# A change to a kernel

A Trainium2 kernel in raw Bass. Each change is traced through the code before it is run; then its result is given, and at the end why.

## The inputs

From the reference program:

~~~python
kernel_name = 'mk_xattn_seq_d4_seqx_r4_111c97'
~~~

The reference program's inputs, by name, type and shape:

~~~text
x: float32 [16, 256, 256]
ctx_1024: float32 [16, 77, 256]
mask_1x1xSxS_ik0: int32 [1, 1, 256, 256]
L0_xattn_mq_w: float32 [16, 256, 16]
L0_xattn_mq_b: float32 [16, 16]
L0_xattn_mk_w: float32 [16, 256, 16]
L0_xattn_mk_b: float32 [16, 16]
L0_xattn_mv_w: float32 [16, 256, 16]
L0_xattn_mv_b: float32 [16, 16]
L0_xattn_m_proj_w: float32 [256, 256]
L0_xattn_m_proj_b: float32 [256]
L0_xattn_cq_w: float32 [16, 256, 16]
L0_xattn_cq_b: float32 [16, 16]
L0_xattn_ck_w: float32 [16, 256, 16]
L0_xattn_ck_b: float32 [16, 16]
L0_xattn_cv_w: float32 [16, 256, 16]
L0_xattn_cv_b: float32 [16, 16]
L0_xattn_c_proj_w: float32 [256, 256]
L0_xattn_c_proj_b: float32 [256]
L0_xattn_f_w1: float32 [256, 1024]
L0_xattn_f_b1: float32 [1024]
L0_xattn_f_w2: float32 [1024, 256]
L0_xattn_f_b2: float32 [256]
L0_xattn_ln1_g: float32 [256]
L0_xattn_ln1_b: float32 [256]
L0_xattn_ln2_g: float32 [256]
L0_xattn_ln2_b: float32 [256]
L0_xattn_ln3_g: float32 [256]
L0_xattn_ln3_b: float32 [256]
L1_xattn_sa_wq: float32 [256, 256]
L1_xattn_sa_bq: float32 [256]
L1_xattn_sa_wk: float32 [256, 256]
L1_xattn_sa_bk: float32 [256]
L1_xattn_sa_wv: float32 [256, 256]
L1_xattn_sa_bv: float32 [256]
L1_xattn_sa_wo: float32 [256, 256]
L1_xattn_sa_bo: float32 [256]
L1_xattn_ca_wq: float32 [256, 256]
L1_xattn_ca_bq: float32 [256]
L1_xattn_ca_wk: float32 [256, 256]
L1_xattn_ca_bk: float32 [256]
L1_xattn_ca_wv: float32 [256, 256]
L1_xattn_ca_bv: float32 [256]
L1_xattn_ca_wo: float32 [256, 256]
L1_xattn_ca_bo: float32 [256]
L1_xattn_ln1_g: float32 [256]
L1_xattn_ln1_b: float32 [256]
L1_xattn_ln2_g: float32 [256]
L1_xattn_ln2_b: float32 [256]
L1_xattn_ln3_g: float32 [256]
L1_xattn_ln3_b: float32 [256]
L1_xattn_router_w: float32 [256, 8]
L1_xattn_router_b: float32 [8]
L1_xattn_e_w1: float32 [8, 256, 1024]
L1_xattn_e_b1: float32 [8, 1024]
L1_xattn_e_w2: float32 [8, 1024, 256]
L1_xattn_e_b2: float32 [8, 256]
L2_xattn_sa_wq: float32 [256, 256]
L2_xattn_sa_bq: float32 [256]
L2_xattn_sa_wk: float32 [256, 256]
L2_xattn_sa_bk: float32 [256]
L2_xattn_sa_wv: float32 [256, 256]
L2_xattn_sa_bv: float32 [256]
L2_xattn_sa_wo: float32 [256, 256]
L2_xattn_sa_bo: float32 [256]
L2_xattn_ca_wq: float32 [256, 256]
L2_xattn_ca_bq: float32 [256]
L2_xattn_ca_wk: float32 [256, 256]
L2_xattn_ca_bk: float32 [256]
L2_xattn_ca_wv: float32 [256, 256]
L2_xattn_ca_bv: float32 [256]
L2_xattn_ca_wo: float32 [256, 256]
L2_xattn_ca_bo: float32 [256]
L2_xattn_ff_w1: float32 [1024, 256]
L2_xattn_ff_b1: float32 [1024]
L2_xattn_ff_w2: float32 [256, 1024]
L2_xattn_ff_b2: float32 [256]
L2_xattn_ln1_g: float32 [256]
L2_xattn_ln1_b: float32 [256]
L2_xattn_ln2_g: float32 [256]
L2_xattn_ln2_b: float32 [256]
L2_xattn_ln3_g: float32 [256]
L2_xattn_ln3_b: float32 [256]
L3_xattn_Wq: float32 [256, 256]
L3_xattn_bq: float32 [256]
L3_xattn_Wk: float32 [256, 256]
L3_xattn_bk: float32 [256]
L3_xattn_Wv: float32 [256, 256]
L3_xattn_bv: float32 [256]
L3_xattn_Wo: float32 [256, 256]
L3_xattn_ln_gamma: float32 [256]
L3_xattn_ln_beta: float32 [256]
~~~

## The kernel

This version passes the check below. Parts that the changes do not touch are left out, as marked.

~~~python
from contextlib import ExitStack
import numpy as np
import concourse.bass as bass
import concourse.mybir as mybir
F32, BF16 = mybir.dt.float32, mybir.dt.bfloat16
I32, U32 = mybir.dt.int32, mybir.dt.uint32
ALU = mybir.AluOpType
ACT = mybir.ActivationFunctionType
AX = mybir.AxisListType
P = 128
B, S, D = 16, 256, 256
H, HD = 16, 16
C = 77
FF, E = 1024, 8
LANES = 2
NB = 2 * LANES
TRIPS = B // NB
KT = D // P
FT = FF // P
QT = S // P
NPART = 3
STACK = 6 * HD
EPS = 1e-5
GROUP = S
UNROLL = 2
GROUPS = -(-(2 * B * S // GROUP + E) // UNROLL) * UNROLL
SW = 10.5
LEAD = 12.0
NEG = -float(2 ** 100)
SCALE = HD ** -0.5
class Token:
    def __init__(self, line, k, back=0):
        self.line, self.k, self.back = line, k, back
    @property
    def prev(self):
        return Token(self.line, self.k, 1)
class Late:
    def __init__(self):
        self.tokens = ()
class Line:
    def __init__(self, sem, step, ahead):
        self.sem, self.step, self.ahead, self.n = sem, step, ahead, 0
    def count(self):
        self.n += 1
        return Token(self, self.n)
class Loop:
    ENGINES = ("sync", "tensor", "scalar", "vector", "gpsimd")
    def __init__(self, nc, ctx, name, trips):
        self.nc, self.ctx, self.name, self.trips = nc, ctx, name, trips
        self.queue = {e: [] for e in self.ENGINES}
        self.before = []
        self.lines = {}
        self.owner = {}
        self.carrier = {e: ctx.enter_context(nc.semaphore(f"{name}_{e}_waits")) for e in self.ENGINES}
    def line(self, name, owner, step):
        if name not in self.lines:
            sem = self.ctx.enter_context(self.nc.semaphore(f"{self.name}_{name}"))
            self.lines[name] = Line(sem, step, not (owner == "gpsimd" and step == 16))
            self.owner[name] = owner
        return self.lines[name]
    def do(self, engine, emit):
        line = self.line(f"{engine}_done", engine, 1)
        self.queue[engine].append(("do", emit, line))
        return line.count()
    def quiet(self, engine, emit):
        self.queue[engine].append(("do", emit, None))
    def dma(self, engine, stream, emit):
        line = self.line(f"dma_{stream}", engine, 16)
        self.queue[engine].append(("do", emit, line))
        return line.count()
    def dma_ahead(self, stream, emit):
        name = f"dma_{stream}"
        if name not in self.lines:
            self.line(name, "gpsimd", 16).ahead = True
        line = self.lines[name]
        self.queue["gpsimd"].append(("next", emit, line))
        self.before.append(("next", emit, line))
        return line.count()
    def wait_ahead(self, token):
        self.queue["gpsimd"].append(("wait", (token,), True))
        self.before.append(("wait", token, None))
    def wait(self, engine, *tokens, alone=None):
        self.queue[engine].append(("wait", tokens, engine in ("sync", "gpsimd") if alone is None else alone))
    def emit(self, block):
        for engine in self.ENGINES:
            getter = {"sync": block.sync, "tensor": block.tensor, "scalar": block.scalar,
                      "vector": block.vector, "gpsimd": block.gpsimd}[engine]
            getter(lambda eng, engine=engine: self.run(engine, eng))
    def run(self, engine, eng):
# ... lines 90 to 99 left out
        with eng.Fori(0, self.trips) as i:
# ... lines 101 to 103 left out
            for kind, what, line in self.queue[engine]:
                if kind != "wait":
                    ins = what(following if kind == "next" else i)
                    if line is not None:
                        ins.then_inc(line.sem, line.step)
                    continue
                for t in flat(what):
                    assert t.line.ahead or not t.back
                    level = t.k + (t.line.n if t.line.ahead and not t.back else 0)
                    if seen.get(id(t.line), -1) >= level:
                        continue
# ... lines 115 to 121 left out
def flat(tokens):
    for t in tokens:
        if isinstance(t, Token):
            yield t
        elif isinstance(t, Late):
            yield from (x.prev for x in flat(t.tokens))
        else:
            yield from flat(t)
class Buffer:
    def __init__(self, ap):
        self.ap, self.ready, self.carried = ap, (), Late()
        self.free = (self.carried,)
    def written(self, *tokens):
        self.ready, self.free = tokens, ()
    def read(self, *tokens):
        self.free += tokens
    def close(self):
        self.carried.tokens = () if self.free == (self.carried,) else self.free
class View:
    def __init__(self, base, ap):
        self.base, self.ap = base, ap
    @property
    def free(self):
        return self.base.free
    @property
    def ready(self):
        return self.base.ready
    def written(self, *tokens):
        self.base.written(*tokens)
    def read(self, *tokens):
        self.base.read(*tokens)
class Ring:
    def __init__(self, aps):
        self.buffers, self.at = [Buffer(ap) for ap in aps], 0
    def next(self):
        self.at += 1
        return self.buffers[(self.at - 1) % len(self.buffers)]
def whole(handle):
    return handle[tuple(slice(None) for _ in handle.shape)]
class Work:
    def __init__(self, nc, ctx, name, loop, tiles, psum_of=None):
        self.nc, self.ctx, self.name, self.loop = nc, ctx, name, loop
        self.nt, self.t = tiles, tiles * P
        self.all = []
        if psum_of is not None:
            self.sc, self.pj = psum_of.sc, psum_of.pj
            self.pv = self.psum("pv", [1])
    def sb(self, name, shape, dt=F32):
        return whole(self.ctx.enter_context(self.nc.sbuf_tensor(f"{self.name}_{name}", shape, dt)))
    def buffer(self, name, shape, dt=F32):
        b = Buffer(self.sb(name, shape, dt))
        self.all.append(b)
        return b
    def ring(self, name, n, shape, dt=F32):
        r = Ring([self.sb(f"{name}{k}", shape, dt) for k in range(n)])
        self.all += r.buffers
        return r
    def psum(self, name, banks, width=512):
        r = Ring([whole(self.ctx.enter_context(self.nc.psum_tensor(f"{self.name}_{name}{k}", [P, b, width], F32)))
                  for k, b in enumerate(banks)])
        self.all += r.buffers
        return r
    def close(self):
        for b in self.all:
            b.close()
def take_turns(first, second, lead):
    ready = [[0.0, 0, first], [lead, 1, second]]
    tensor_free = 0.0
    while ready:
        ready.sort(key=lambda c: c[:2])
        try:
            held, latency = next(ready[0][2])
        except StopIteration:
            ready.pop(0)
            continue
        tensor_free = max(tensor_free, ready[0][0]) + held
        ready[0][0] = tensor_free + latency
def lane(steps, w, first):
    for b in range(first, NB, LANES):
        yield from steps(w, b)
def to_features(w, x, scale=None, bias=None):
    nc, loop = w.nc, w.loop
    dst = w.xt.next()
    loop.wait("scalar", dst.free)
    puts = []
    for b in range(w.nt // QT):
        bank = w.pj.next()
        loop.wait("tensor", bank.free, x.ready)
        for k in range(KT):
            for q in range(QT):
                turned = loop.do("tensor", lambda i, b=b, k=k, q=q, bank=bank: nc.tensor.transpose(
                    bank.ap[:, 0, k * S + q * P:k * S + (q + 1) * P], x.ap[:, QT * b + q, k * P:(k + 1) * P], w.identf))
        x.read(turned)
        loop.wait("scalar", turned)
        if scale is None:
            put = loop.do("scalar", lambda i, b=b, bank=bank: nc.scalar.activation(
                dst.ap[:, :, b * S:(b + 1) * S], bank.ap[:, 0, :].rearrange("p (k t) -> p k t", k=KT), ACT.Copy))
        else:
            for k in range(KT):
                put = loop.do("scalar", lambda i, b=b, k=k, bank=bank: nc.scalar.activation(
                    dst.ap[:, k, b * S:(b + 1) * S], bank.ap[:, 0, k * S:(k + 1) * S], ACT.Identity,
                    bias=bias[:, k:k + 1], scale=scale[:, k:k + 1]))
        bank.free = (put,)
        puts.append(put)
    dst.written(*puts)
    return dst
def normalise(w, x, out):
    nc, loop = w.nc, w.loop
# ... lines 230 to 232 left out
        got = loop.do("vector", lambda i, t=t: nc.vector.bn_stats(st.ap[:, t, :], x.ap[:, t, :]))
    loop.wait("vector", got, mv.free, alone=True)
    for t in range(w.nt):
        got = loop.do("vector", lambda i, t=t: nc.vector.bn_aggr(mv.ap[:, t, :], st.ap[:, t, :]))
    st.free = (got,)
    loop.wait("gpsimd", got, rs.free)
    e = loop.do("gpsimd", lambda i: nc.gpsimd.tensor_scalar(rs.ap[:, 0, :], mv.ap[:, :, 1], EPS, None, ALU.add))
    loop.wait("gpsimd", e)
    r = loop.do("gpsimd", lambda i: nc.gpsimd.tensor_tensor(rs.ap[:, 1, :], rs.ap[:, 0, :], w.minus_half, ALU.pow))
    yield 0, 5.5
    loop.wait("vector", r, out.free)
    for t in range(w.nt):
        put = loop.do("vector", lambda i, t=t: nc.vector.tensor_scalar(
            out.ap[:, t, :], x.ap[:, t, :], mv.ap[:, t, 0:1], rs.ap[:, 1, t:t + 1], ALU.subtract, ALU.mult))
    x.read(put)
    mv.free = rs.free = (put,)
    out.written(put)
    yield 0, 1.5
def gain_and_shift(w, x, g, b):
    nc, loop = w.nc, w.loop
    over = lambda row: row.unsqueeze(1).broadcast_to([P, w.nt, D])
    loop.wait("gpsimd", x.ready, x.free)
    m = loop.do("gpsimd", lambda i: nc.gpsimd.tensor_tensor(x.ap, x.ap, over(g), ALU.mult))
    loop.wait("gpsimd", m)
    a = loop.do("gpsimd", lambda i: nc.gpsimd.tensor_tensor(x.ap, x.ap, over(b), ALU.add))
    x.written(a)
def project_parts(w, weight, bias, x, n, parts):
    nc, loop = w.nc, w.loop
    rest = w.rest
    loop.wait("scalar", parts.free)
    loop.wait("vector", rest.free)
    bank = w.pj.next()
    loop.wait("tensor", bank.free, x.ready)
    for m in range(KT):
        for k in range(KT):
            mm = loop.do("tensor", lambda i, k=k, m=m: nc.tensor.matmul(
                bank.ap[:, 0, m * n:(m + 1) * n], weight[:, k, m * P:(m + 1) * P], x.ap[:, k, 0:n],
                start=(k == 0), stop=(k == KT - 1)))
    x.read(mm)
    loop.wait("scalar", mm)
    for m in range(KT):
        p1 = loop.do("scalar", lambda i, m=m: nc.scalar.activation(
            parts.ap[:, 0, m, 0:n], bank.ap[:, 0, m * n:(m + 1) * n], ACT.Identity, bias=bias[:, m:m + 1]))
    loop.wait("vector", p1)
    for m in range(KT):
        r1 = loop.do("vector", lambda i, m=m: nc.vector.scalar_tensor_tensor(
            rest.ap[:, m, 0:n], bank.ap[:, 0, m * n:(m + 1) * n], bias[:, m:m + 1], parts.ap[:, 0, m, 0:n],
            ALU.add, ALU.subtract))
    bank.free = (r1,)
    loop.wait("scalar", r1)
    p2 = loop.do("scalar", lambda i: nc.scalar.activation(parts.ap[:, 1, :, 0:n], rest.ap[:, :, 0:n], ACT.Copy))
    loop.wait("vector", p2)
    p3 = loop.do("vector", lambda i: nc.vector.tensor_tensor(
        parts.ap[:, 2, :, 0:n], rest.ap[:, :, 0:n], parts.ap[:, 1, :, 0:n], ALU.subtract))
    rest.free = (p3,)
    parts.written(p3)
def send_parts(w, parts, scratch, n, name):
    nc, loop = w.nc, w.loop
    put_v = scratch.ap[:, 0:D * n].rearrange("s (m p t) -> m p s t", m=KT, p=P)
    loop.wait("sync", parts.ready, scratch.free)
    for m in range(KT):
        out = loop.dma("sync", f"{w.name}_{name}_out", lambda i, m=m: nc.sync.dma_start(
            put_v[m], parts.ap[:, :, m, 0:n]))
    parts.read(out)
    scratch.written(out)
def stack_parts(w, scratch, stacked, n, runs, name):
    nc, loop = w.nc, w.loop
    get_v = scratch.ap[:, 0:D * n].rearrange("s (d x) -> s d x", d=HD)
    loop.wait("sync", scratch.ready, stacked.free)
    for first, count, same in runs:
        rows = slice(first * HD, (first + count) * HD)
        if same is None:
            src = get_v[0:count]
        else:
            src = get_v[same:same + 1].broadcast_to([count, HD, H * n])
        back = loop.dma("sync", f"{w.name}_{name}_in", lambda i, rows=rows, src=src: nc.sync.dma_start(
            stacked.ap[rows].rearrange("r h t -> r (h t)"), src))
    scratch.free = (back,)
    stacked.written(back)
Q_RUNS = [(0, 3, 0), (3, 2, 1), (5, 1, 2)]
K_RUNS = [(0, 3, None), (3, 2, None), (5, 1, None)]
def project_values(w, weight, x, tiles, values):
    nc, loop = w.nc, w.loop
    bank = w.pj.next()
    loop.wait("tensor", bank.free, x.ready)
    for j, (at, keys) in enumerate(tiles):
        for k in range(KT):
            mm = loop.do("tensor", lambda i, j=j, at=at, keys=keys, k=k: nc.tensor.matmul(
                bank.ap[0:keys, 0, j * D:(j + 1) * D], x.ap[:, k, at:at + keys], weight[:, k, :],
                start=(k == 0), stop=(k == KT - 1)))
    x.read(mm)
    loop.wait("vector", values.free, mm)
    n, keys = len(tiles), tiles[0][1]
    put = loop.do("vector", lambda i: nc.vector.tensor_copy(
        values.ap[0:keys, 0:n, :, 0:HD],
        bank.ap[0:keys, 0, 0:n * D].rearrange("p (t h d) -> p t h d", h=H, d=HD)))
    bank.free = (put,)
    values.written(put)
def attend(w, qs, ks, values, n, causal, mask, heads_t, bv):
    nc, loop = w.nc, w.loop
    G = 2
    key_tiles = -(-n // P)
    maxima = w.maxima
    loop.wait("vector", maxima.free)
    def add_mask(ap, m):
        return loop.do("tensor", lambda i: nc.tensor.matmul(ap, w.identb, m, start=False, stop=True))
    def query_major(hp):
        bank = w.sc.next()
        loop.wait("tensor", bank.free, qs.ready, ks.ready)
        for j in range(G):
            h = G * hp + j
            off = 0
            for q in range(QT):
                m = P * (q + 1) if causal else n
                mm = loop.do("tensor", lambda i, j=j, h=h, q=q, m=m, off=off: nc.tensor.matmul(
                    bank.ap[:, j, off:off + m], qs.ap[0:STACK, h, q * P:(q + 1) * P],
                    ks.ap[0:STACK, h, 0:m], start=True, stop=(mask is None)))
                if mask is not None:
                    mo, mw = (off + q * P, P) if causal else (off, n)
                    mm = add_mask(bank.ap[:, j, mo:mo + mw], mask[0][:, q, :])
                off += m
        loop.wait("vector", mm)
        heads = slice(G * hp, G * (hp + 1))
        if causal:
            off = 0
            for q in range(QT):
                m = P * (q + 1)
                r = loop.do("vector", lambda i, q=q, m=m, off=off: nc.vector.tensor_reduce(
                    maxima.ap[:, q, heads], bank.ap[:, :, off:off + m], AX.X, ALU.max))
                off += m
        else:
            r = loop.do("vector", lambda i: nc.vector.tensor_reduce(
                maxima.ap[:, :, heads].rearrange("p q h -> p h q"),
                bank.ap[:, :, 0:QT * n].rearrange("p j (q n) -> p j q n", q=QT), AX.X, ALU.max))
        bank.free = (r,)
        return r
    def shift_rows(got_max):
        bank = w.pj.next()
        loop.wait("tensor", bank.free, got_max)
        for q in range(QT):
            tr = loop.do("tensor", lambda i, q=q: nc.tensor.transpose(
                bank.ap[0:H, 0, q * P:(q + 1) * P], maxima.ap[:, q, :], w.identf))
        maxima.free = (tr,)
        nm, rest = w.shift, w.rest.ap[0:H, 0, :]
        src = bank.ap[0:H, 0, 0:S]
        loop.wait("scalar", tr, nm.free)
        p1 = loop.do("scalar", lambda i: nc.scalar.mul(nm.ap[:, 0, :], src, -1.0))
        loop.wait("vector", p1, w.rest.free)
        r1 = loop.do("vector", lambda i: nc.vector.scalar_tensor_tensor(
            rest, src, -1.0, nm.ap[:, 0, :], ALU.mult, ALU.subtract))
        bank.free = (r1,)
        loop.wait("vector", r1)
        p2 = loop.do("vector", lambda i: nc.vector.tensor_copy(nm.ap[:, 1, :], rest))
        loop.wait("vector", p2)
        p3 = loop.do("vector", lambda i: nc.vector.tensor_tensor(nm.ap[:, 2, :], rest, nm.ap[:, 1, :], ALU.subtract))
        w.rest.free = (p3,)
        loop.wait("sync", p3, w.shift_dram.free)
        out = loop.dma("sync", f"{w.name}_shift_out", lambda i: nc.sync.dma_start(
            w.shift_dram.ap.rearrange("s h t -> h s t"), nm.ap))
        nm.free = (out,)
        loop.wait("sync", out)
        back = loop.dma("sync", f"{w.name}_shift_in", lambda i: nc.sync.dma_start(
            qs.ap[STACK:STACK + NPART, :, :], w.shift_dram.ap))
        w.shift_dram.free = (back,)
        return back
    spans = []
    width = 0
    for kt in range(key_tiles):
        q0 = kt * P if causal else 0
        spans.append((min(P, n - kt * P), q0, S - q0, width))
        width += S - q0
    rows = min(P, n)
    def key_major(g, shifted):
        pr = w.prob.next()
        for hp in range(2):
            bank = w.sc.next()
            loop.wait("tensor", bank.free, shifted)
            for j in range(G):
                h = 4 * g + G * hp + j
                for kt, (kn, q0, qn, at) in enumerate(spans):
                    mm = loop.do("tensor", lambda i, bank=bank, j=j, h=h, kt=kt, kn=kn, q0=q0, qn=qn, at=at: nc.tensor.matmul(
                        bank.ap[0:kn, j, at:at + qn], ks.ap[0:STACK + NPART, h, kt * P:kt * P + kn],
                        qs.ap[0:STACK + NPART, h, q0:q0 + qn], start=True, stop=(mask is None)))
                    if mask is not None:
                        mn = P if causal else qn
                        mm = add_mask(bank.ap[:, j, at:at + mn], mask[1][:, kt, :])
            loop.wait("scalar", mm, pr.free)
            ex = loop.do("scalar", lambda i, hp=hp, bank=bank: nc.scalar.activation(
                pr.ap[0:rows, G * hp:G * (hp + 1), 0:width], bank.ap[0:rows, :, 0:width], ACT.Exp, scale=SCALE))
            bank.free = (ex,)
        pr.written(ex)
        return pr, mm
    def weigh_values(g, pr, o_bank):
        loop.wait("tensor", pr.ready, values.ready, o_bank.free)
        base = (g % 2) * S
        for kt, (kn, q0, qn, at) in enumerate(spans):
            for j in range(4):
                mm = loop.do("tensor", lambda i, j=j, kt=kt, kn=kn, q0=q0, qn=qn, at=at: nc.tensor.matmul(
                    o_bank.ap[32 * j:32 * j + 32, 0, base + q0:base + S],
                    values.ap[0:kn, kt, 4 * g + j, :], pr.ap[0:kn, j, at:at + qn],
                    start=(kt == 0), stop=(kt == key_tiles - 1), tile_position=(0, 32 * j)))
        pr.free = (mm,)
        return mm
    for hp in range(H // G):
        got_max = query_major(hp)
        yield (1.0, 0.3) if n > P else (0.5, 0.4)
    shifted = shift_rows(got_max)
    yield 0.4, 6.5
    pending, raws = None, []
    for g in range(H // 4 + 1):
        if g < H // 4:
            pr, scored = key_major(g, shifted)
            yield (2.0, 0) if n > P else (0.9, 0.7)
        if pending is not None:
            if (g - 1) % 2 == 0:
                o_bank = w.pv.next()
            mm = weigh_values(g - 1, pending, o_bank)
            if (g - 1) % 2 == 1:
                raw = w.raw.next()
                loop.wait("vector", mm, raw.free)
                ev = loop.do("vector", lambda i, raw=raw, o_bank=o_bank: nc.vector.tensor_copy(
                    raw.ap, o_bank.ap[:, 0, :]))
                raw.written(ev)
                o_bank.free = (ev,)
                raws.append(raw)
            yield 0.8, 0
        pending = pr
    qs.free = ks.free = (scored,)
    values.free = (mm,)
    yield 0, 1
    normed = w.normed
    loop.wait("vector", normed.free)
    for q in range(QT):
# ... lines 466 to 474 left out
        rc = loop.do("vector", lambda i, q=q, per_head=per_head: nc.vector.reciprocal(
            w.recip[:, q, :], per_head[:, :, HD]))
        loop.wait("vector", rc)
        mu = loop.do("vector", lambda i, per_head=per_head, q=q: nc.vector.tensor_tensor(
            normed.ap[:, q, :].rearrange("p (h c) -> p h c", c=HD), per_head[:, :, 0:HD],
            w.recip[:, q, :].unsqueeze(2).broadcast_to([P, H, HD]), ALU.mult))
        bank.free = (mu,)
    for raw in raws:
        raw.free = (tr,)
# ... lines 484 to 486 left out
    for q in range(QT):
        for k in range(KT):
            tr = loop.do("tensor", lambda i, q=q, k=k, bank=bank: nc.tensor.transpose(
                bank.ap[:, 0, k * S + q * P:k * S + (q + 1) * P], normed.ap[:, q, k * P:(k + 1) * P], w.identf))
    normed.free = (tr,)
    loop.wait("scalar", tr, heads_t.free)
    for k in range(KT):
        put = loop.do("scalar", lambda i, k=k, bank=bank: nc.scalar.activation(
            heads_t.ap[:, k, :], bank.ap[:, 0, k * S:(k + 1) * S], ACT.Identity, bias=bv[:, k:k + 1]))
    bank.free = (put,)
    heads_t.written(put)
    yield 0.9, 1.3
def project_out(w, weight, heads_t, residual, x):
    nc, loop = w.nc, w.loop
    kt = heads_t.ap.shape[1]
    loop.wait("vector", residual.ready, x.free)
    for a in range(0, w.nt, 2):
# ... lines 504 to 514 left out
        bank.free = (put,)
    heads_t.read(mm)
    residual.read(put)
    x.written(put)
    yield 0.85 * kt, 0.3
def add_bias(w, x, row, out):
    nc, loop = w.nc, w.loop
    loop.wait("gpsimd", x.ready, out.free)
    put = loop.do("gpsimd", lambda i: nc.gpsimd.tensor_tensor(
        out.ap, x.ap, row.unsqueeze(1).broadcast_to([P, w.nt, D]), ALU.add))
    x.read(put)
    out.written(put)
def feed_forward(w, w1, b1, w2, xt, residual, x):
    nc, loop = w.nc, w.loop
    hid = w.hidden
    loop.wait("scalar", hid.free)
    for f0 in range(0, FT, 2):
        bank = w.pj.next()
        loop.wait("tensor", bank.free, xt.ready)
        for f in (f0, f0 + 1):
            for k in range(KT):
                mm = loop.do("tensor", lambda i, f=f, k=k, bank=bank: nc.tensor.matmul(
                    bank.ap[:, 0, (f % 2) * S:(f % 2 + 1) * S], w1[:, k, f * P:(f + 1) * P], xt.ap[:, k, :],
                    start=(k == 0), stop=(k == KT - 1)))
        loop.wait("scalar", mm)
        for f in (f0, f0 + 1):
            put = loop.do("scalar", lambda i, f=f, bank=bank: nc.scalar.activation(
                hid.ap[:, f, :], bank.ap[:, 0, (f % 2) * S:(f % 2 + 1) * S], ACT.Relu, bias=b1[:, f:f + 1]))
        bank.free = (put,)
        yield 1.7, 0
    xt.read(mm)
    hid.written(put)
    yield from project_out(w, w2, hid, residual, x)
def route(w, rw, rb, xt, pick):
    nc, loop = w.nc, w.loop
# ... lines 550 to 552 left out
    for t in range(w.nt):
        for k in range(KT):
            mm = loop.do("tensor", lambda i, t=t, k=k: nc.tensor.matmul(
                bank.ap[:, 0, t * E:(t + 1) * E], xt.ap[:, k, t * P:(t + 1) * P], rw[:, k, :],
                start=(k == 0), stop=(k == KT - 1)))
    xt.read(mm)
    logit, prob = r["logit"], r["prob"]
    per_tile = lambda a: a.unsqueeze(2).broadcast_to([P, w.nt, E])
    def v(emit, *waits):
        loop.wait("vector", *waits)
        return loop.do("vector", emit)
    a = v(lambda i: nc.vector.tensor_tensor(
        logit, bank.ap[:, 0, 0:w.nt * E].rearrange("p (t e) -> p t e", e=E),
        rb.unsqueeze(1).broadcast_to([P, w.nt, E]), ALU.add), mm)
    bank.free = (a,)
    a = v(lambda i: nc.vector.tensor_reduce(r["max"], logit, AX.X, ALU.max), a)
# ... lines 569 to 585 left out
    yield 0, 4
    a = v(lambda i: nc.vector.tensor_scalar(r["one_e2"], r["e2"], 1.0, None, ALU.add), e)
    a = v(lambda i: nc.vector.reciprocal(pick.ap[:, :, 2], r["one_e2"]), a)
    a = v(lambda i: nc.vector.tensor_tensor(pick.ap[:, :, 3], r["e2"], pick.ap[:, :, 2], ALU.mult), a)
    pick.written(a)
def chain(engine, sem):
    count = [0]
    def link(ins):
        count[0] += 1
        ins.then_inc(sem, 1)
        engine.wait_ge(sem, count[0])
    return link
def place_pairs(nc, ctx, a, pick_dram, rows_dram, owner_dram):
    def sb(name, shape, dt=F32):
        return whole(ctx.enter_context(nc.sbuf_tensor("place_" + name, shape, dt)))
    n_tiles = B * QT
    pick = sb("pick", [P, n_tiles, 4])
    before, ones = sb("before", [P, P]), sb("ones", [P, P])
# ... lines 604 to 616 left out
    within = whole(ctx.enter_context(nc.psum_tensor("place_within", [P, n_tiles * E], F32)))
    sums = whole(ctx.enter_context(nc.psum_tensor("place_sums", [P, n_tiles * E], F32)))
    by_tile = lambda ap: ap.rearrange("p (t e) -> p t e", e=E)
    with nc.semaphore("place_loaded") as loaded, nc.semaphore("place_member") as member_done, \
            nc.semaphore("place_summed") as summed, nc.semaphore("place_chain") as steps_done, \
            nc.semaphore("place_rows") as rows_done, nc.Block() as block:
        @block.sync
        def _(eng):
            loads = [(pick.rearrange("p (n q) c -> p n (q c)", q=QT), pick_dram.rearrange("n p q c -> p n (q c)")),
                     (before, a["before"]), (ones, a["ones"]), (iota_e, a["iota"].partition_broadcast(P)),
                     (steps, a["steps"].partition_broadcast(P)), (group_no, a["group_no"].partition_broadcast(1))]
            for dst, src in loads:
                eng.dma_start(dst, src).then_inc(loaded, 16)
            eng.wait_ge(loaded, 16 * len(loads))
            eng.wait_ge(rows_done, 1)
            eng.dma_start(rows_dram.rearrange("t p s -> p t s"), rows_u).then_inc(loaded, 16)
            eng.dma_start(owner_dram, owner_i).then_inc(loaded, 16)
            eng.wait_ge(loaded, 16 * (len(loads) + 2))
        @block.tensor
        def _(eng):
            eng.wait_ge(member_done, 1)
            eng.matmul(within, before, member.rearrange("p t e -> p (t e)"), start=True, stop=True)
            eng.matmul(sums, ones, member.rearrange("p t e -> p (t e)"), start=True, stop=True).then_inc(summed, 1)
        @block.vector
        def _(eng):
            link = chain(eng, steps_done)
            eng.wait_ge(loaded, 16 * 6)
            for k in range(2):
                link(eng.tensor_tensor(chosen[k], iota_e.unsqueeze(1).broadcast_to([P, n_tiles, E]),
                                       pick[:, :, k:k + 1].broadcast_to([P, n_tiles, E]), ALU.is_equal))
            eng.tensor_tensor(member, chosen[0], chosen[1], ALU.add).then_inc(member_done, 1)
            eng.wait_ge(summed, 1)
# ... lines 649 to 657 left out
            upto = scan[at]
            link(eng.tensor_tensor(over, upto[:, n_tiles - 1, :].unsqueeze(2).broadcast_to([P, E, S // 16]),
                                   steps.unsqueeze(1).broadcast_to([P, E, S // 16]), ALU.is_gt))
            link(eng.tensor_reduce(groups, over, AX.X, ALU.add))
            link(eng.tensor_copy(ends[0], groups))
            last, stride = 0, 1
            while stride < E:
                x, y = ends[last], ends[1 - last]
                link(eng.tensor_copy(y[:, 0:stride], x[:, 0:stride]))
                link(eng.tensor_tensor(y[:, stride:E], x[:, stride:E], x[:, 0:E - stride], ALU.add))
                last, stride = 1 - last, 2 * stride
            end = ends[last]
            link(eng.tensor_tensor(base, end, groups, ALU.subtract))
            link(eng.tensor_scalar(base, base, float(GROUP), None, ALU.mult))
            link(eng.tensor_tensor(row, upto, total, ALU.subtract))
            link(eng.tensor_tensor(row, row, base.unsqueeze(1).broadcast_to([P, n_tiles, E]), ALU.add))
            link(eng.tensor_tensor(row, by_tile(within), row, ALU.add))
            for k in range(2):
                link(eng.tensor_tensor(hit, chosen[k], row, ALU.mult))
                link(eng.tensor_reduce(rows_f[:, :, k], hit, AX.X, ALU.add))
            link(eng.tensor_copy(rows_u, rows_f))
            link(eng.tensor_tensor(passed, end[0:1, 0:E - 1].unsqueeze(1).broadcast_to([1, GROUPS, E - 1]),
                                   group_no.unsqueeze(2).broadcast_to([1, GROUPS, E - 1]), ALU.is_le))
            link(eng.tensor_reduce(owner_f, passed, AX.X, ALU.add))
            eng.tensor_copy(owner_i, owner_f).then_inc(rows_done, 1)
def spread_pairs(nc, ctx, x_dram, rows_dram, sorted_dram):
    many = 8
    rows = [whole(ctx.enter_context(nc.sbuf_tensor(f"spread_rows{t}", [P, 2], U32))) for t in range(many)]
    x = whole(ctx.enter_context(nc.sbuf_tensor("spread_x", [P, many, D], F32)))
    x_v = x_dram.rearrange("(i m) (q p) d -> i p (m q) d", m=many // QT, p=P)
    trips = B * QT // many
    with nc.semaphore("spread_loaded") as loaded, nc.semaphore("spread_sent") as sent, \
            nc.semaphore("spread_waits") as waits, nc.Block() as block:
        @block.gpsimd
        def _(eng):
            with eng.Fori(0, trips) as i:
# ... lines 694 to 698 left out
                for t in range(many):
                    for k in range(2):
                        eng.indirect_dma_start(
                            sorted_dram, bass.IndirectOffsetOnAxis(ap=rows[t][:, k:k + 1], axis=0),
                            x[:, t, :], None).then_inc(sent, 16)
                eng.wait_ge(sent, (i + 1) * (32 * many))
class Constants:
    def __init__(self, nc, ctx, name):
        self.nc, self.ctx, self.name, self.loads, self.fills = nc, ctx, name, [], []
    def sb(self, name, shape, dt=F32):
        return whole(self.ctx.enter_context(self.nc.sbuf_tensor(f"{self.name}_{name}", shape, dt)))
    def weight(self, name, src):
        rows, cols = src.shape
        t = self.sb(name, [P, rows // P, cols])
        self.loads.append((t[:, :, :], src.rearrange("(k p) n -> p k n", p=P)))
        return t
    def load(self, name, shape, src, dt=F32):
        t = self.sb(name, shape, dt)
        self.loads.append((t[tuple(slice(None) for _ in shape)], src))
        return t
    def fill(self, ap, value):
        self.fills.append((ap, value))
    def emit(self):
        nc = self.nc
        with nc.semaphore(f"{self.name}_loaded") as loaded, nc.semaphore(f"{self.name}_filled") as filled, \
                nc.Block() as block:
            @block.sync
            def _(eng):
                for dst, src in self.loads:
                    eng.dma_start(dst, src).then_inc(loaded, 16)
                eng.wait_ge(loaded, 16 * len(self.loads))
            @block.gpsimd
            def _(eng):
                for k, (ap, value) in enumerate(self.fills):
                    eng.memset(ap, value).then_inc(filled, 1)
                    eng.wait_ge(filled, k + 1)
                eng.wait_ge(filled, len(self.fills))
def common_psum(w):
    w.sc = w.psum("scores", [2, 2])
    w.pj = w.psum("project", [1, 1])
def attention_buffers(w, c, dram, width):
    w.tok = w.ring("tok", 4, [P, QT, D])
    w.xt = w.ring("xt", 1, [P, KT, S])
    w.parts_q = w.buffer("parts_q", [P, NPART, KT, S], BF16)
    w.parts_k = w.buffer("parts_k", [P, NPART, KT, S], BF16)
    w.rest = w.buffer("rest", [P, KT, S])
    w.qs = w.buffer("qs", [P, H, S], BF16)
    w.hidden = View(w.qs, w.qs.ap.rearrange("p h t -> p (h t)").bitcast(F32).rearrange("p (f t) -> p f t", t=S))
    w.ks = w.buffer("ks", [STACK + NPART, H, S], BF16)
    w.values = w.buffer("values", [P, QT, H, 32])
    w.ctx_ks = w.buffer("ctx_ks", [STACK + NPART, H, C], BF16)
    w.ctx_values = w.buffer("ctx_values", [C, 1, H, 32])
    w.maxima = w.buffer("maxima", [P, QT, H])
    w.shift = w.buffer("shift", [H, NPART, S], BF16)
    w.prob = w.ring("prob", 2, [P, 4, width])
    w.raw = w.ring("raw", 2, [P, 2 * S])
    w.normed = w.buffer("normed", [P, QT, D])
    w.recip = w.sb("recip", [P, QT, H])
    w.heads_t = w.buffer("heads_t", [P, KT, S])
    w.ctx_t = w.buffer("ctx_t", [P, KT, C])
    w.loaded = w.buffer("loaded", [P, QT, D])
    norm_buffers(w)
    w.q_dram, w.k_dram, w.c_dram, w.shift_dram = [Buffer(dram[n]) for n in ("q", "k", "c", "shift")]
    w.all += [w.q_dram, w.k_dram, w.c_dram, w.shift_dram]
    for values, ks in ((w.values, w.ks), (w.ctx_values, w.ctx_ks)):
        c.fill(values.ap[:, :, :, HD:HD + 1], 1.0)
        c.fill(values.ap[:, :, :, HD + 1:32], 0.0)
        c.fill(ks.ap[STACK:STACK + NPART, :, :], 1.0)
def norm_buffers(w):
    w.ln_stats = w.buffer("ln_stats", [P, w.nt, 6])
    w.ln_moments = w.buffer("ln_moments", [P, w.nt, 2])
    w.ln_rstd = w.buffer("ln_rstd", [P, 2, w.nt])
def self_attention(w, wt, xt, mask, causal, heads_t, following):
# ... lines 772 to 776 left out
    send_parts(w, w.parts_k, w.k_dram, S, "k")
    stack_parts(w, w.q_dram, w.qs, S, Q_RUNS, "q")
    stack_parts(w, w.k_dram, w.ks, S, K_RUNS, "k")
    yield 1.7, 0.1
    project_values(w, wt["v"], xt, [(t * P, P) for t in range(QT)], w.values)
    yield 1.7, 0
    context_operands(w, following)
    yield 1.6, SW
    yield from attend(w, w.qs, w.ks, w.values, S, causal, mask, heads_t, v_bias)
def context_operands(w, wt):
    project_parts(w, wt["k"], wt["biases"][1], w.ctx_t, C, w.parts_k)
    send_parts(w, w.parts_k, w.c_dram, C, "c")
    project_values(w, wt["v"], w.ctx_t, [(0, C)], w.ctx_values)
    stack_parts(w, w.c_dram, w.ctx_ks, C, K_RUNS, "c")
def cross_attention(w, wt, xt, heads_t):
    q_bias, _, v_bias = wt["biases"]
    project_parts(w, wt["q"], q_bias, xt, S, w.parts_q)
    send_parts(w, w.parts_q, w.q_dram, S, "q")
    stack_parts(w, w.q_dram, w.qs, S, Q_RUNS, "q")
    yield 1.7, 14
    yield from attend(w, w.qs, w.ctx_ks, w.ctx_values, C, False, None, heads_t, v_bias)
def attention_layer(w, wt, kind, xt, x, mask=None, causal=False, following=None):
    if wt["out_bias"] is not None:
        residual = w.tok.next()
        add_bias(w, x, wt["out_bias"], residual)
# ... lines 802 to 810 left out
def pre_norm(w, x, gain, shift):
    xn = w.tok.next()
    yield from normalise(w, x, xn)
    xt = to_features(w, xn, gain, shift)
    yield 0.9, 1.2
    return xt
def post_norm_into(w, x, out, gain, shift):
    yield from normalise(w, x, out)
    gain_and_shift(w, out, gain, shift)
    yield 0, 2
def post_norm(w, x, gain, shift):
    out = w.tok.next()
    yield from post_norm_into(w, x, out, gain, shift)
    return out
def fetch(w, buf, stream, ahead, emit):
    loop = w.loop
    loop.wait("gpsimd", buf.free)
    if ahead:
        buf.written(loop.dma_ahead(f"{w.name}_{stream}_ahead", emit))
        buf.first.tokens = buf.ready
    else:
        buf.written(loop.dma("gpsimd", f"{w.name}_{stream}", emit))
def loaded_ahead(buf):
    buf.first = Late()
    buf.ready = (buf.first,)
def next_sequence(b):
    return (b + LANES, False) if b + LANES < NB else (b % LANES, True)
def fetch_tokens(w, src, b):
    at, ahead = next_sequence(b)
    fetch(w, w.loaded, "x", ahead, lambda i: w.nc.gpsimd.dma_start(w.loaded.ap, src(at)(i)))
def fetch_context(w, ctx_t, b):
    at, ahead = next_sequence(b)
    fetch(w, w.ctx_t, "ctx", ahead, lambda i: w.nc.gpsimd.dma_start(w.ctx_t.ap, ctx_t(at)(i)))
def store(w, x, dst, name):
    nc, loop = w.nc, w.loop
    loop.wait("sync", x.ready)
    x.read(loop.dma("sync", f"{w.name}_{name}", lambda i: nc.sync.dma_start(dst(i), x.ap)))
def sequence(ap, b):
    v = ap.rearrange("(i b) (q p) d -> i b p q d", b=NB, p=P)
    return lambda i: v[i, b]
def pairs(ap):
    v = ap.rearrange("(i b) (q p) d -> i p (b q) d", b=NB, p=P)
    return lambda i: v[i]
def by_feature(c, name, packed, at, n):
    return packed[:, at:at + n]
def build(nc, a, out):
    def scratch(name, shape, dt=F32):
        return nc.dram_tensor(name, shape, dt, kind="Internal").ap()
    x1 = scratch("x_moe_in", [B, S, D])
    pick_dram = scratch("pick", [B, P, QT, 4])
    rows_dram = scratch("pair_rows", [B * QT, P, 2], U32)
    owner_dram = scratch("group_expert", [1, GROUPS], I32)
    sorted_dram = scratch("sorted_in", [GROUPS * GROUP, D])
    result_dram = scratch("sorted_out", [GROUPS * GROUP, D])
    dram = [{"q": scratch(f"q_parts{b}", [NPART, D * S], BF16), "k": scratch(f"k_parts{b}", [NPART, D * S], BF16),
             "c": scratch(f"ctx_k_parts{b}", [NPART, D * C], BF16),
             "shift": scratch(f"shift_parts{b}", [NPART, H, S], BF16)} for b in range(LANES)]
    ctx_v = a["ctx_t"].rearrange("(k p) (i b t) -> i b p k t", p=P, b=NB, t=C)
    ctx_t = lambda b: lambda i: ctx_v[i, b]
    cols, rows = a["columns"], a["rows"]
    def common(c):
        packed = c.load("columns", [P, len(COLUMNS)], cols)
        column = lambda name: packed[:, COLUMNS.index((name, 0)):COLUMNS.index((name, 0)) + sum(n == name for n, _ in COLUMNS)]
        identf = c.load("identity", [P, P], a["identity"])
        return column, identf
    def row(c, name):
        r = c.load("row_" + name, [P, D], rows[ROWS.index(name)].partition_broadcast(P))
        return r[:, :]
    def attention_weights(c, column, layer, at, names, bias_names, out_bias):
        wt = {k: c.weight(f"{layer}_{at}_{k}", a[n]) for k, n in zip("qkvo", names)}
        wt["biases"] = [column(n) for n in bias_names]
        wt["out_bias"] = row(c, out_bias) if out_bias else None
        return wt
    def attention_works(ctx, c, loop, identf, name, width):
        shared = Work(nc, ctx, name, loop, QT)
        common_psum(shared)
        loop.next_trip = c.load("next_trip", [1, TRIPS], a["next_trip"].partition_broadcast(1), I32)
# ... lines 888 to 891 left out
        for b in range(LANES):
# ... lines 893 to 896 left out
            loaded_ahead(w.ctx_t)
            works.append(w)
        return shared, works
    with ExitStack() as ctx:
        c = Constants(nc, ctx, "a_const")
        column, identf = common(c)
        loop = Loop(nc, ctx, "a", TRIPS)
# ... lines 904 to 927 left out
        with nc.semaphore("sorted_cleared") as cleared, nc.Block() as block:
            @block.vector
            def _(eng):
                eng.tensor_copy(works[0].identb, works[0].identf)
                eng.tensor_copy(mask_b[:, :, :], causal_f[:, :, :])
            @block.sync
            def _(eng):
                rows_each = GROUPS * GROUP // P
                eng.dma_start(sorted_dram.rearrange("(p r) d -> p r d", p=P),
                              zeros[:, :].unsqueeze(1).broadcast_to([P, rows_each, D])).then_inc(cleared, 16)
                eng.wait_ge(cleared, 16)
        mask = (Diagonal(mask_b[:, 0, :]), Diagonal(mask_b[:, 1, :]))
# ... lines 940 to 974 left out
    with ExitStack() as ctx:
# ... lines 976 to 978 left out
        loop = Loop(nc, ctx, "b", GROUPS // UNROLL)
        w = Work(nc, ctx, "b", loop, QT)
        w.identf = identf[:, :]
        w.xt = w.ring("xt", 2, [P, KT, GROUP])
        xs = w.ring("x", 2, [P, QT, D])
        ys = w.ring("y", 2, [P, QT, D])
        w1s = w.ring("w1_", UNROLL, [P, KT, FF])
        w2s = w.ring("w2_", UNROLL, [P, FT, D])
        b1s = w.ring("b1_", UNROLL, [P, FT])
# ... lines 988 to 996 left out
        def load(g):
            w1, w2, b1, b2, x = w1s.next(), w2s.next(), b1s.next(), b2s.next(), xs.next()
            def w1_load(i):
                expert[g] = nc.sync.value_load(owner[0:1, bass.ds(i * UNROLL + g, 1)], min_val=0, max_val=E - 1)
                return nc.sync.dma_start(w1.ap, w1_v[expert[g]])
            loop.wait("sync", w1.free, w2.free, b1.free, b2.free, x.free)
            w1.written(loop.dma("sync", f"w1_{g}", w1_load))
            x.written(loop.dma("sync", f"x_{g}", lambda i: nc.sync.dma_start(x.ap, in_v[i, g])))
            b1.written(loop.dma("sync", f"b1_{g}", lambda i: nc.sync.dma_start(b1.ap, a["e_b1"][expert[g]])))
            w2.written(loop.dma("sync", f"w2_{g}", lambda i: nc.sync.dma_start(w2.ap, w2_v[expert[g]])))
            b2.written(loop.dma("sync", f"b2_{g}", lambda i: nc.sync.dma_start(
                b2.ap, a["L1_xattn_e_b2"][expert[g]].partition_broadcast(P))))
            return w1, w2, b1, b2, x
        def hide(got):
# ... lines 1011 to 1013 left out
            for f0 in range(0, FT, 2):
                bank = w.pj.next()
                loop.wait("tensor", bank.free, xt.ready, w1.ready)
                for f in (f0, f0 + 1):
                    for k in range(KT):
                        mm = loop.do("tensor", lambda i, f=f, k=k, bank=bank: nc.tensor.matmul(
                            bank.ap[:, 0, (f % 2) * GROUP:(f % 2 + 1) * GROUP], w1.ap[:, k, f * P:(f + 1) * P],
                            xt.ap[:, k, :], start=(k == 0), stop=(k == KT - 1)))
                loop.wait("scalar", mm)
                for f in (f0, f0 + 1):
# ... lines 1024 to 1026 left out
                bank.free = (put,)
            xt.read(mm)
            w1.free, b1.free = (mm,), (put,)
            hid.written(put)
            return hid
        def finish(g, got, hid):
# ... lines 1033 to 1043 left out
            put = loop.do("vector", lambda i: nc.vector.tensor_tensor(
                y.ap, bank.ap[:, 0, :].rearrange("p (q n) -> p q n", q=QT),
                b2.ap.unsqueeze(1).broadcast_to([P, QT, D]), ALU.add))
            bank.free = b2.free = (put,)
            loop.wait("scalar", put)
            y.free = (loop.dma("scalar", f"y_{g}", lambda i: nc.scalar.dma_start(out_v[i, g], y.ap)),)
        got = [load(g) for g in range(UNROLL)]
        hid = hide(got[0])
        for g in range(UNROLL):
            following = hide(got[g + 1]) if g + 1 < UNROLL else None
            finish(g, got[g], hid)
            hid = following
# ... lines 1056 to 1058 left out
    with ExitStack() as ctx:
        c = Constants(nc, ctx, "c_const")
        column, identf = common(c)
        loop = Loop(nc, ctx, "c", TRIPS)
# ... lines 1063 to 1069 left out
        L3 = attention_weights(c, column, "l3", "cross", [f"L3_xattn_W{k}" for k in "qkvo"],
                               [f"L3_xattn_b{k}" for k in "qkv"], None)
        g, s = row(c, "L3_xattn_ln_gamma"), row(c, "L3_xattn_ln_beta")
        ln3 = {k: row(c, n1(f"ln3_{k}")) for k in "gb"}
        mask_i = works[0].prob.buffers[0].ap[:, 0:QT, 0:S].bitcast(I32)
        mask_f = works[0].prob.buffers[1].ap[:, 0:QT, 0:S]
        c.loads.append((mask_i, a["mask"].rearrange("(q p) k -> p q k", p=P)))
        mask_q = c.sb("mask_q", [P, QT, S], BF16)
        mask_k = c.sb("mask_k", [P, QT, S], BF16)
        c.emit()
        with nc.semaphore("mask_f_done") as mask_f_done, nc.semaphore("mask_turned") as mask_turned, nc.Block() as block:
            mask_bank = shared.pj.buffers[0].ap
            @block.vector
            def _(eng):
                eng.tensor_copy(works[0].identb, works[0].identf)
                eng.tensor_scalar(mask_f[:, :, :], mask_i[:, :, :], 0.0, NEG, ALU.is_equal, ALU.mult).then_inc(mask_f_done, 1)
                eng.wait_ge(mask_f_done, 1)
                eng.tensor_copy(mask_q[:, :, :], mask_f[:, :, :])
                eng.wait_ge(mask_turned, 1)
                eng.tensor_copy(mask_k[:, :, :], mask_bank[:, 0, :].rearrange("p (k q) -> p k q", k=QT))
            @block.tensor
            def _(eng):
                eng.wait_ge(mask_f_done, 1)
                for k in range(QT):
                    for q in range(QT):
                        ins = eng.transpose(mask_bank[:, 0, k * S + q * P:k * S + (q + 1) * P],
                                            mask_f[:, q, k * P:(k + 1) * P], works[0].identf)
                ins.then_inc(mask_turned, 1)
# ... lines 1098 to 1104 left out
        def fetch_pairs(w, b):
# ... lines 1106 to 1120 left out
            for j in range(2 * QT):
                fetch(w, y, "y", ahead, lambda i, j=j: nc.gpsimd.indirect_dma_start(
                    y.ap[:, j, :], None, result_dram, bass.IndirectOffsetOnAxis(ap=rows.ap[:, j:j + 1], axis=0)))
            rows.free = y.ready
        def mix_experts(w):
# ... lines 1126 to 1132 left out
            for q in range(QT):
                put = loop.do("vector", lambda i, q=q: nc.vector.scalar_tensor_tensor(
                    out.ap[:, q, :], y.ap[:, 2 * q + 1, :], pick.ap[:, q, 3:4], out.ap[:, q, :], ALU.mult, ALU.add))
            x.read(mid)
            y.free = pick.free = (put,)
            out.written(put)
            yield 0, 1.5
            return out
# ... lines 1141 to 1173 left out
    def __init__(self, tile):
        self.tile = tile
    def __getitem__(self, _):
        return self.tile
_VECTORS = (["L0_xattn_ln1_g", "L0_xattn_ln1_b", "L0_xattn_ln2_g", "L0_xattn_ln2_b", "L0_xattn_ln3_g",
# ... lines 1179 to 1182 left out
_TURNED = [n for n in _VECTORS if n[-2:] in ("bq", "bk") or n[-3:-1] == "q_" or n[-4:] in ("mq_b", "mk_b", "cq_b", "ck_b")]
_SIZES = {"L0_xattn_f_b1": FF, "L2_xattn_ff_b1": FF}
COLUMNS = [(n, k) for n in _VECTORS for k in range(_SIZES.get(n, D) // P)]
ROWS = (["L0_xattn_m_proj_b", "L0_xattn_c_proj_b", "L0_xattn_f_b2", "L2_xattn_ff_b2",
# ... lines 1187 to 1189 left out
def kernel(**inputs):
    import concourse.bacc as bacc
    from concourse.bass_utils import run_bass_kernel_spmd
    v = {k: np.asarray(x) for k, x in inputs.items()}
    turn = lambda x: np.moveaxis(x.reshape(x.shape[:-1] + (H, HD)), -1, -2).reshape(x.shape)
    arrays = {"x": v["x"], "mask": v["mask_1x1xSxS_ik0"].reshape(S, S),
              "ctx_t": v["ctx_1024"].reshape(B * C, D).T,
# ... lines 1197 to 1228 left out
    ins = {n: nc.dram_tensor(f"in_{n}", x.shape, mybir.dt.from_np(x.dtype), kind="ExternalInput").ap()
           for n, x in arrays.items()}
    out = nc.dram_tensor("out", (B, S, D), F32, kind="ExternalOutput").ap()
# ... lines 1232 to 1235 left out
~~~

## The check

Each version is built for the chip and then run in the instruction-level simulator with its race detector on. The run must end, and the outputs must be finite and agree with the reference within bounds. A version can fail by a data race, a semaphore race, a deadlock, NaN or inf, wrong values, a read of memory that it has not written, or a refusal by the build. The simulator fills memory that was never written with NaN and refuses most reads of bytes that still belong to an earlier tile.

## Change 1, to the kernel above

~~~diff
--- before.py
+++ after.py
@@ -285,32 +285,37 @@
     p3 = loop.do("vector", lambda i: nc.vector.tensor_tensor(
         parts.ap[:, 2, :, 0:n], rest.ap[:, :, 0:n], parts.ap[:, 1, :, 0:n], ALU.subtract))
     rest.free = (p3,)
+    parts.each = (p1, p2, p3)
     parts.written(p3)
 def send_parts(w, parts, scratch, n, name):
     nc, loop = w.nc, w.loop
-    put_v = scratch.ap[:, 0:D * n].rearrange("s (m p t) -> m p s t", m=KT, p=P)
-    loop.wait("sync", parts.ready, scratch.free)
-    for m in range(KT):
-        out = loop.dma("sync", f"{w.name}_{name}_out", lambda i, m=m: nc.sync.dma_start(
-            put_v[m], parts.ap[:, :, m, 0:n]))
-    parts.read(out)
-    scratch.written(out)
+    put_v = scratch.ap[:, 0:D * n].rearrange("s (m p t) -> s p m t", m=KT, p=P)
+    loop.wait("sync", scratch.free)
+    sent = []
+    for s in range(NPART):
+        loop.wait("sync", parts.each[s])
+        sent.append(loop.dma("sync", f"{w.name}_{name}_out{s}", lambda i, s=s: nc.sync.dma_start(
+            put_v[s], parts.ap[:, s, :, 0:n])))
+    parts.read(*sent)
+    scratch.each = sent
+    scratch.written(*sent)
 def stack_parts(w, scratch, stacked, n, runs, name):
     nc, loop = w.nc, w.loop
     get_v = scratch.ap[:, 0:D * n].rearrange("s (d x) -> s d x", d=HD)
-    loop.wait("sync", scratch.ready, stacked.free)
+    loop.wait("sync", stacked.free)
     for first, count, same in runs:
         rows = slice(first * HD, (first + count) * HD)
         if same is None:
-            src = get_v[0:count]
+            src, last = get_v[0:count], count - 1
         else:
-            src = get_v[same:same + 1].broadcast_to([count, HD, H * n])
+            src, last = get_v[same:same + 1].broadcast_to([count, HD, H * n]), same
+        loop.wait("sync", scratch.each[last])
         back = loop.dma("sync", f"{w.name}_{name}_in", lambda i, rows=rows, src=src: nc.sync.dma_start(
             stacked.ap[rows].rearrange("r h t -> r (h t)"), src))
     scratch.free = (back,)
     stacked.written(back)
 Q_RUNS = [(0, 3, 0), (3, 2, 1), (5, 1, 2)]
-K_RUNS = [(0, 3, None), (3, 2, None), (5, 1, None)]
+K_RUNS = [(5, 1, None), (3, 2, None), (0, 3, None)]
 def project_values(w, weight, x, tiles, values):
     nc, loop = w.nc, w.loop
     bank = w.pj.next()
@@ -386,14 +391,11 @@
         loop.wait("vector", p2)
         p3 = loop.do("vector", lambda i: nc.vector.tensor_tensor(nm.ap[:, 2, :], rest, nm.ap[:, 1, :], ALU.subtract))
         w.rest.free = (p3,)
-        loop.wait("sync", p3, w.shift_dram.free)
-        out = loop.dma("sync", f"{w.name}_shift_out", lambda i: nc.sync.dma_start(
-            w.shift_dram.ap.rearrange("s h t -> h s t"), nm.ap))
-        nm.free = (out,)
-        loop.wait("sync", out)
-        back = loop.dma("sync", f"{w.name}_shift_in", lambda i: nc.sync.dma_start(
-            qs.ap[STACK:STACK + NPART, :, :], w.shift_dram.ap))
-        w.shift_dram.free = (back,)
+        for s in range(NPART):
+            loop.wait("sync", (p1, p2, p3)[s])
+            back = loop.dma("sync", f"{w.name}_shift_in", lambda i, s=s: nc.sync.dma_start(
+                qs.ap[STACK + s:STACK + s + 1, :, :], nm.ap[:, s, :]))
+        nm.free = (back,)
         return back
     spans = []
     width = 0
~~~

### Trace

1. The diff in order.
   - `project_parts` adds the attribute `parts.each = (p1, p2, p3)`.
   - `send_parts` changes its DRAM view to "s p m t". It issues three DMAs (one per part) instead of two (one per m), on streams `_out0`, `_out1`, `_out2`, each behind its own token. It then sets `scratch.each`.
   - `stack_parts` waits for `scratch.each[last]` per run instead of `scratch.ready`.
   - `K_RUNS` is reversed.
   - `shift_rows` drops the trip through `w.shift_dram`. Three SBUF to SBUF DMAs now go from `nm.ap[:, s, :]` to partition 96+s of `qs`, all on `_shift_in`.

2. Is each part complete at its token?
   - p1 is the token of the second of two scalar activations (m=0,1) into `parts.ap[:, 0, m, 0:n]`. Both count on `scalar_done`, and ScalarE is strict FIFO, so reaching the later count covers both.
   - p2 is one activation that writes both m of part 1, and p3 is one vector instruction that writes part 2.
   - DMA s reads only `parts.ap[:, s, :, 0:n]`. While DMA 0 runs, r1 and the other instructions only read part 0, and p2 and p3 write parts 1 and 2. No write overlaps a read.

3. Does the new view place the same bytes?
   - Old: `put_v[m]` is [p, s, t] at offset s·row + m·128·n + p·n + t, fed by `parts[p, s, m, t]`.
   - New: `put_v[s]` is [p, m, t] at the same offset, fed by the same element. Both sides are [128, 2, n].
   - For n=256, part 1, m=1, p=3, t=0 goes to 32768+768 of row 1 in both. For n=77 the bound is D·77 = 19712, the size of `c_dram`'s row. Partitions stay in dim 0 on the SBUF side.

4. Can the next `project_parts` overwrite parts still being sent?
   - `parts.read(*sent)` puts all three out tokens into `free`. `written(p3)` had emptied it earlier.
   - The scalar queue waits for `parts.free` before p1, so parts 0 and 1 are guarded there.
   - Part 2 is written by vector behind `loop.wait("vector", p2)`, and p2 follows that scalar wait. The order reaches it through p1 and p2.
   - `parts_k` is used for k and then for the context. The context's `each` is replaced inside `project_parts`, directly before its own `send_parts`, so no stale tokens are used. The q and k calls sit in partly omitted lines of `self_attention`, but they use two separate Buffer objects.

5. Run dependencies in `stack_parts`.
   - Q_RUNS: (0,3,0) reads part 0 and waits for each[0]. (3,2,1) reads part 1 and waits for each[1]. (5,1,2) reads part 2 and waits for each[2]. Each is exact.
   - K_RUNS: (5,1) reads `get_v[0:1]` and waits for each[0]. (3,2) reads `get_v[0:2]` but waits only for each[1].
   - The out DMAs sit on different semaphores and DMA completion is not FIFO. The sync queue, however, has already waited for each[0] in front of the (5,1) run.
   - (0,3) reads parts 0 to 2 after the waits for each[0], each[1] and each[2]. In the old run order, (0,3) first, it would have waited only for each[2]. The reversed list puts the waits for each[0] and each[1] in front of it.

6. Are the K rows still right? `rows` comes from `first`, so rows 80-95 get part 0, 48-79 get parts 0 and 1, and 0-47 get parts 0, 1 and 2. That is the same layout in another issue order, and the destinations are disjoint.

7. Reuse of scratch and completion.
   - `scratch.free = (back,)` is the third increment of an `_in` group. It needs 3·16 on that line, and all three must land to give it. An intermediate count is never waited for.
   - The next `send_parts` waits for `scratch.free` before all three outs.
   - The `_outs` lines carry one DMA per send. The next one on a line is issued after sync has waited for the former out and for back, so two in flight never share a line's count.
   - `stacked.written(back)` covers all runs for the tensor engine.

8. New lines and Late tokens.
   - The names `_out0` to `_out2` make new sync lines with step 16 and `ahead` True, so `back` tokens pass the assertion.
   - Three outs for each of q, k and c replace one each, and `_shift_out` goes. That is five more semaphores per lane, ten per loop, against the 256 on the core, of which some are reserved.
   - The priming of lines in `run` is left out. It receives lines of the same kind as those it already handles.

9. The shift: data and tokens.
   - p1 is scalar's write of `nm.ap[:, 0, :]`, p2 vector's write of part 1, p3 vector's write of part 2. DMA s waits for the matching token.
   - Old path: `nm[h,s,t]` → dram[s,h,t] → `qs[96+s,h,t]`. New path: `nm.ap[:, s, :]` walks h then t into `qs[96+s]`, h then t. For s=2, h=5, t=7 both end at element 5·256+7 of partition 98.

10. Is the operand pair legal?
    - The source is [16, 256] over 16 partitions in dim 0. The destination is [1, 16, 256], one partition in dim 0 with later steps of 256 elements inside its row of 4096. Neither side steps partitions in a later dim.
    - Both hold 4096 bf16 elements, so there is no cast on the sync queue.
    - The ranks differ. In `stack_parts` the pair [48, 4096] against [3, 16, 4096] already differs in rank with equal counts, so that in itself is accepted.
    - Both operands are in SBUF, which DMA reaches. The 512-byte runs are far below any descriptor limit.

11. May `qs` partitions 96-98 be overwritten at that moment?
    - Earlier readers are the `key_major` matmuls (`scored`) and readers of `hidden`, a View that records on `qs`.
    - `stack_parts` waits on sync for `stacked.free` before loading `qs`, and the shift DMAs come later on the same queue. The removed wait was only for p3, `shift_dram.free` and `out`, none of which guarded `qs`.
    - `query_major` reads only `qs.ap[0:STACK]`, so it does not touch these rows.

12. Reuse of `nm`, and readers of the new rows.
    - `back` is the third of three on `_shift_in`. Tensor waits for `shifted` = back before `key_major`, at 48 for the first call and 96 for the second, so all three have landed.
    - `nm.free = (back,)` holds the next scalar p1. The next vector p2 and p3 writes follow p1. The next call's DMA waits for that p1, so its increments cannot fill this count early.
    - `qs.free` becomes `scored`, which follows tensor's wait for `shifted`.

13. Does removing `w.shift_dram` leave something dangling? Its `free` stays `(carried,)`, and `close` then sets empty tokens. Nothing reads that DRAM now.

14. Deadlock? Sync waits for p1, p2, p3 in the order the engines make them. In `shift_rows`, p1 to p3 need nothing from the new DMAs, since `nm.free` names the preceding call. In `send_parts`, p1 depends only on earlier outs. Wait positions on sync are the former ones or looser.

15. Weighing. No fault was found. The riskiest accesses are the K run (3,2) reading part 0 behind a wait for part 1, closed by the earlier wait for each[0] under the reversed `K_RUNS`, and the direct DMA into `qs[96+s]`, closed by `stacked.free` on sync and the cumulative `back`. The remaining doubt is how the builder treats the [16,256] to [1,16,256] pair. The forecast is a pass.

Verdict before the run: it passes the check (chance of passing: 88 in 100).

### Result

The version passed the check.

## Why change 1 passed

A near version failed with a semaphore race:

~~~text
SemaphoreRace: SP (I-233) waits for semaphore $112 a_dma_a0_q_out >= 400, which can be met by SP (I-190) (incremented it to 400) and also by SP (I-202) (incremented it to 432): on hardware the wait may pass after either.
~~~

From that version to this one:

~~~diff
--- before.py
+++ after.py
@@ -295,9 +295,9 @@
     for s in range(NPART):
         loop.wait("sync", parts.each[s])
-        sent.append(loop.dma("sync", f"{w.name}_{name}_out", lambda i, s=s: nc.sync.dma_start(
+        sent.append(loop.dma("sync", f"{w.name}_{name}_out{s}", lambda i, s=s: nc.sync.dma_start(
             put_v[s], parts.ap[:, s, :, 0:n])))
-    parts.read(sent[-1])
+    parts.read(*sent)
     scratch.each = sent
-    scratch.written(sent[-1])
+    scratch.written(*sent)
 def stack_parts(w, scratch, stacked, n, runs, name):
     nc, loop = w.nc, w.loop
~~~

The easiest break is the partial wait. `stack_parts` now starts its first Q run behind `scratch.each[last]`, while sync may still have the DMAs of parts 1 and 2 in flight. The line that keeps it right is the stream name `f"{w.name}_{name}_out{s}"`: each part counts on its own semaphore, and only one DMA per send increments it.

The near version put all three on `_out`. Its message shows the effect: the wait on `a_dma_a0_q_out >= 400` can be met by I-190 (to 400) and by I-202 (to 432). In DMA counts these are 25 and 27, so I-202 is two DMAs later, likely part 2 of the same send, and I-233 is likely the wait for `each[0]`.

The Trainium skill's DMA page states the rule: a DMA's engines finish independently, so two DMAs in flight on one semaphore can fill each other's count.

Separate lines go with `parts.read(*sent)`, since the last token no longer counts the other two. `scratch.written(*sent)` keeps `ready` complete in the same way, though `stack_parts` now waits on `scratch.each` instead. `_in` and `_shift_in` still share one line, but only their last token is waited for, which needs every increment. The reversed `K_RUNS` lets the (3, 2) run rely on sync's earlier wait for `each[0]`.

The trace in hindsight. Step 7 decided it ("two in flight never share a line's count"), with step 5 on run order.

Steps 7 and 12 are false on absolute values: "It needs 3·16 on that line" and "48 for the first call and 96 for the second". `level = t.k + (t.line.n if t.line.ahead and not t.back else 0)` adds n, the line's count per trip, so in the first trip these are 16·(3+n) and, for the second call, 16·(6+n). The ordering argument survives.

Step 14 is false in "p1 depends only on earlier outs": scalar also waits for `mm`, and tensor for `bank.free, x.ready`.

Steps 4 and 8 leaned on left-out lines of `self_attention` and `run`. The pass settles, for build and simulator, the [16, 256] to [1, 16, 256] doubt; the chip was not run.

To carry over. When one wait for several DMAs is split into a wait per DMA, check that each DMA waited for separately has its own semaphore, or that every increment its wait does not count is ordered after that wait or after the increments it counts, and that the buffer's reuse tokens then cover all of them. DMAs may share a semaphore if only their full total is awaited.
